# A change to a kernel

A Trainium2 kernel in raw Bass for eight cores. Each change is traced through the code before it is run; then its result is given, and at the end why.

## The inputs

From the reference program:

~~~python
kernel_name = 'mk_sandwich_d1_jaxref_1024_ed3015'
def setup_inputs(seed: int = 0):
    np.random.seed(seed)
    _w = jnp.asarray
    def _L0_attn_setup():
        import jax, jax.numpy as jnp
        import numpy as np
        B, L, C = (2, 4096, 1024)
        H, WIN = (16, 128)
        D = C // H
        key = jax.random.key(seed)
        ks = jax.random.split(key, 9)
        s = 0.02
        return {'x': jax.random.normal(ks[0], (B, L, C), jnp.float32), 'wq': jax.random.normal(ks[1], (C, C), jnp.float32) * s, 'bq': jnp.zeros((C,), jnp.float32), 'wk': jax.random.normal(ks[2], (C, C), jnp.float32) * s, 'bk': jnp.zeros((C,), jnp.float32), 'wv': jax.random.normal(ks[3], (C, C), jnp.float32) * s, 'bv': jnp.zeros((C,), jnp.float32), 'wo': jax.random.normal(ks[4], (C, C), jnp.float32) * s, 'bo': jnp.zeros((C,), jnp.float32)}
    _L0_attn_in = _L0_attn_setup()
    def _L0_ffn_setup():
        import jax, jax.numpy as jnp
        import numpy as np
        B, S, D_MODEL, D_HIDDEN = (4, 2048, 1024, 4096)
        def act_quant(x):
            scale = 127.0 / jnp.clip(jnp.max(jnp.abs(x), axis=-1, keepdims=True), 1e-05)
            return jnp.clip(jnp.round(x * scale), -128, 127) / scale
        def weight_quant(w):
            scale = 1.0 / jnp.clip(jnp.mean(jnp.abs(w)), 1e-05)
            return jnp.clip(jnp.round(w * scale), -1, 1) / scale
        def bit_linear(x, w):
            xq = x + jax.lax.stop_gradient(act_quant(x) - x)
            wq = w + jax.lax.stop_gradient(weight_quant(w) - w)
            return jnp.einsum('bsd,hd->bsh', xq, wq)
        def depthwise_conv1d(x_bcl, w, b):
            y = jax.lax.conv_general_dilated(x_bcl, w, window_strides=(1,), padding=[(1, 1)], dimension_numbers=('NCH', 'OIH', 'NCH'), feature_group_count=x_bcl.shape[1])
            return y + b[None, :, None]
        key = jax.random.key(seed)
        ks = jax.random.split(key, 5)
        lim1 = 1.0 / np.sqrt(D_MODEL)
        lim2 = 1.0 / np.sqrt(D_HIDDEN)
        limc = 1.0 / np.sqrt(3.0)
        return {'x': jax.random.normal(ks[0], (B, S, D_MODEL), dtype=jnp.float32), 'w1': jax.random.uniform(ks[1], (D_HIDDEN, D_MODEL), jnp.float32, -lim1, lim1), 'conv_w': jax.random.uniform(ks[2], (D_HIDDEN, 1, 3), jnp.float32, -limc, limc), 'conv_b': jax.random.uniform(ks[3], (D_HIDDEN,), jnp.float32, -limc, limc), 'w2': jax.random.uniform(ks[4], (D_MODEL, D_HIDDEN), jnp.float32, -lim2, lim2)}
    _L0_ffn_in = _L0_ffn_setup()
    _d = {
        "L0_attn_x": _L0_attn_in["x"],
        "L0_attn_wq": _L0_attn_in["wq"],
        "L0_attn_bq": _L0_attn_in["bq"],
        "L0_attn_wk": _L0_attn_in["wk"],
        "L0_attn_bk": _L0_attn_in["bk"],
        "L0_attn_wv": _L0_attn_in["wv"],
        "L0_attn_bv": _L0_attn_in["bv"],
        "L0_attn_wo": _L0_attn_in["wo"],
        "L0_attn_bo": _L0_attn_in["bo"],
        "L0_ffn_w1": _L0_ffn_in["w1"],
        "L0_ffn_conv_w": _L0_ffn_in["conv_w"],
        "L0_ffn_conv_b": _L0_ffn_in["conv_b"],
        "L0_ffn_w2": _L0_ffn_in["w2"],
    }
    _x0 = _d["L0_attn_x"]
    _d["L0_attn_x"] = jax.random.normal(jax.random.fold_in(jax.random.key(seed), 1), (8, 2048, 1024), dtype=_x0.dtype)
    del _x0
    return _d
~~~

## The kernel

This version passes the check below. Parts that the changes do not touch are left out, as marked.

~~~python
import contextlib
import numpy as np
import concourse.bass as bass
import concourse.mybir as mybir
from concourse.bass_utils import run_bass_kernel_spmd
F32 = mybir.dt.float32
BF16 = mybir.dt.bfloat16
I16 = mybir.dt.int16
F8 = mybir.dt.float8e4
AF = mybir.ActivationFunctionType
ALU = mybir.AluOpType
AXX = mybir.AxisListType.X
T = 2048
D = 1024
NT = T // 128
NC = D // 128
H = 16
NJ = 16
DH = 4096
HCH = 32
TS = 256
NS = T // TS
EPS = 1e-5
def build_nc():
    nc = bass.Bass("TRN2", target_bir_lowering=False,
                   detect_race_conditions=False)
    def din(name, shape):
        return nc.dram_tensor(name, shape, F32, kind="ExternalInput").ap()
# ... lines 29 to 41 left out
    dout = nc.dram_tensor("out", [T, D], F32, kind="ExternalOutput").ap()
    dx2 = nc.dram_tensor("x2sp", [T, D], F32, kind="Internal").ap()
    dw1f = nc.dram_tensor("w1f8", [128, NC * DH], F8, kind="Internal").ap()
    dx3t = nc.dram_tensor("x3tsp", [NT, 128, D], BF16, kind="Internal").ap()
    whole = contextlib.ExitStack()
    def sem(name):
        return whole.enter_context(nc.semaphore(name))
    def sems(name, n):
        return [sem(f"{name}{i}") for i in range(n)]
    def sb(st, name, shape, dt, side=None):
        return st.enter_context(nc.sbuf_tensor(name, shape, dt, side=side))
    def ps(st, name, shape, dt):
        return st.enter_context(nc.psum_tensor(name, shape, dt))
# ... lines 55 to 61 left out
    cws = sb(whole, "cws", [128, 3 * HCH], F32)
    mask01 = sb(whole, "sb_mask01", [128, 384], BF16)
    iden = sb(whole, "sb_iden", [128, 128], BF16)
    idenf = sb(whole, "sb_idenf", [128, 128], F32)
    halves = sb(whole, "sb_halves", [128, 2], F32)
    negC = sb(whole, "negC", [128, H], F32)
    mwc = sb(whole, "mwc", [128, 2], F32)
# ... lines 69 to 71 left out
    ones2 = sb(whole, "ones2", [128, 128], F32)
    mh1 = sb(whole, "mh1", [128, 1], F32)
    NP = H // 2
    LEAD = 24
    NU = NP * NJ
    NG = NP * 8
    VLAG = 5
    SA = 12
# ... lines 80 to 89 left out
    VA = [sb(st1, f"VA{j}", [128, H * 65], BF16) for j in range(NJ)]
    VP = sb(st1, "VP", [128, H * 65], BF16)
    QT = [sb(st1, f"QT{i}", [128, T], BF16) for i in range(2)]
    KT = [sb(st1, f"KT{i}", [128, T], BF16) for i in range(2)]
# ... lines 94 to 131 left out
    NW = 96
# ... lines 133 to 141 left out
    def piece_used(e, k):
        if k < SA:
            e.wait_ge(s_wsA, k + 1)
        else:
            e.wait_ge(s_wdv, k - SA + 1)
# ... lines 147 to 164 left out
        kind, i = slots[r - 2]
# ... lines 166 to 171 left out
    def win(j):
        q0, q1 = (j - 1) * 128, (j + 2) * 128
        c0 = max(0, -q0)
        q0r, q1r = max(q0, 0), min(q1, T)
        return q0r, q1r, c0, c0 + (q1r - q0r)
    mbias3 = mbias.ap().rearrange("p (b q) -> p b q", q=128)
    with nc.Block() as blk:
        @blk.sync
        def _(e):
            def x_load(t):
                if t >= 3:
                    e.wait_ge(s_l1a, t - 2)
                e.dma_start(out=xin[t % 3][:], in_=dx[t * 128:(t + 1) * 128, :]
                            ).then_inc(s_xin[t % 3], 16)
            def w_load(k):
                if k >= 4:
                    piece_used(e, k - 4)
                e.dma_start(out=wst[k % 4][:, :], in_=piece(k)).then_inc(s_wld[k % 4], 16)
            x_load(0)
            e.dma_start(out=idenf[:], in_=diden[:, :]).then_inc(s_idf, 16)
            x_load(1)
            x_load(2)
            e.dma_start(out=bvB[:, :], in_=dbv[0:1, :].partition_broadcast(128)).then_inc(s_bv, 16)
            for dst, src in ((bqs, dbq), (bks, dbk), (cbs, dcb), (cws, dcw), (halves, dhalves)):
                e.dma_start(out=dst[:], in_=src[:, :]).then_inc(s_small, 16)
            for t in range(3, NT):
                if t == 4:
                    e.wait_ge(s_wv, 32)
                x_load(t)
            for k in range(SA):
                w_load(k)
            for k in range(SA, 32 + 4):
                w_load(k)
            def sign_store(k):
                e.wait_ge(s_t3, k + 1)
                e.dma_start(out=dw1f[:, (k // 4) * DH + (k % 4) * 1024:(k // 4) * DH + (k % 4 + 1) * 1024],
                            in_=tern8[k % 4][:, :]).then_inc(s_tst[k % 4], 16)
            for k in range(36, NW):
                w_load(k)
                if k >= 40 and k % 2 == 0:
                    sign_store((k - 40) // 2)
            for k in range(28, 32):
                sign_store(k)
            for i in range(4):
                e.wait_ge(s_tst[i], 16 * 8)
# ... lines 217 to 384 left out
        def _(e):
            def wqk_load(p):
                for name, dst in (("wq", wqs), ("wk", wks)):
                    if p >= 2:
                        e.wait_ge(s_qk, 8 * (p - 2) + 8)
                    e.dma_start(out=dst[p % 2].ap().rearrange("p (i c) -> p i c", i=NC),
                                in_=dw[name].rearrange("(i p) c -> p i c", p=128)[:, :, p * 128:(p + 1) * 128]
                                ).then_inc(s_wqk[p % 2], 16)
            def rstd(t):
                e.wait_ge(s_l1v, t + 1)
                e.tensor_tensor(rs1[t % 2][:, :], ve1[t % 2][:, :], mh1[:, :], ALU.pow).then_inc(s_l1r, 1)
            for i in range(2):
                e.dma_start(out=wvs.ap().rearrange("p (i c) -> p i c", i=NC)[:, 4 * i:4 * i + 4, :],
                            in_=dw["wv"].rearrange("(i p) c -> p i c", p=128)[:, 4 * i:4 * i + 4, :]
                            ).then_inc(s_wv, 16)
            e.wait_ge(s_ones, 1)
            rstd(0)
            rstd(1)
            e.dma_start(out=mask01[:], in_=dmask[:, :]).then_inc(s_mask, 16)
            for t in range(2, NT):
                rstd(t)
                if t == 2:
                    wqk_load(0)
                if t == 4:
                    wqk_load(1)
                if t >= 6:
                    for j in (2 * t - 12, 2 * t - 11):
                        if j < NJ:
                            e.memset(VA[j].ap().rearrange("p (h c) -> p h c", c=65)[:, :, 64:65], 1.0)
            e.memset(VP[:, :], 0.0).then_inc(s_vones, 1)
            e.wait_ge(s_vmm, 32)
            for i in range(2):
                e.dma_start(out=wvs.ap().rearrange("p (i c) -> p i c", i=NC)[:, 4 * i:4 * i + 4, :],
                            in_=dw["wo"].rearrange("(i p) c -> p i c", p=128)[:, 4 * i:4 * i + 4, :]
                            ).then_inc(s_wo, 16)
            for p in range(2, NP):
                wqk_load(p)
            e.wait_ge(s_wo, 32)
# ... lines 423 to 425 left out
            def ownwait(ins):
                nonlocal nv
                ins.then_inc(s_v, 1)
                nv += 1
                e.wait_ge(s_v, nv)
# ... lines 431 to 607 left out
    with nc.Block() as blk:
        @blk.gpsimd
        def _(e):
            e.wait_ge(s_o1, 1)
            for t in range(NT + 1):
                if t < NT:
                    e.wait_ge(s_oaggr, t + 1)
                    e.tensor_tensor(rsA[t % 2][:, :], veA[t % 2][:, :], mh4[:, :], ALU.pow
                                    ).then_inc(s_orr, 1)
                if t >= 1:
                    e.wait_ge(s_x2agg, t)
                    e.tensor_tensor(rsB[(t - 1) % 3][:, :], veB[(t - 1) % 3][:, :], mh4[:, :], ALU.pow
                                    ).then_inc(s_x2rr, 1)
                if t < NT:
                    e.wait_ge(s_y, t + 1)
                    e.wait_ge(s_xre[t % 3], 16 * (t // 3 + 1))
                    if t >= 3:
                        e.wait_ge(s_xc, t - 2)
                        e.wait_ge(s_x2st[t % 3], 16 * (t // 3))
                    e.tensor_tensor(x2f[t % 3][:, :], yat[t % 2][:, :], xre[t % 3][:, :], ALU.add
                                    ).then_inc(s_x2, 1)
                    e.tensor_tensor(dgv[:, 6 * t:6 * t + 6, :], iden6, cw3[:, 6 * t:6 * t + 6, :],
                                    ALU.mult).then_inc(s_dg, 1)
        @blk.sync
        def _(e):
            def x3_store(t):
                e.wait_ge(s_x3ev, t + 1)
                e.dma_start(out=dx3t[t, :, :], in_=x3st[t % 2][:, :]).then_inc(s_x3st[t % 2], 16)
            def x2_store(t):
                e.wait_ge(s_x2, t + 1)
                e.dma_start(out=dx2[t * 128:(t + 1) * 128, :], in_=x2f[t % 3][:, :]
                            ).then_inc(s_x2st[t % 3], 16)
            def x3_load(s):
                for i in range(2):
                    t = 2 * s + i
                    e.wait_ge(s_x3st[t % 2], 16 * (t // 2 + 1))
                    e.dma_start(out=x3w[s].ap().rearrange("p (c n) -> p c n", n=260)[
                                    :, :, 2 + i * 128:2 + (i + 1) * 128],
                                in_=dx3t[t, :, :].rearrange("p (c n) -> p c n", n=128)
                                ).then_inc(s_x3l[s], 16)
            e.dma_start(out=bo2[:, :], in_=dbo[0:1, :].partition_broadcast(2)).then_inc(s_bo, 16)
            for t in range(NT + 3):
                if t < NT:
                    if t >= 3:
                        e.wait_ge(s_x2, t - 2)
                    e.dma_start(out=xre[t % 3][:], in_=dx[t * 128:(t + 1) * 128, :]
                                ).then_inc(s_xre[t % 3], 16)
                if t < 8:
                    e.dma_start(out=w1r[:, t * DH:(t + 1) * DH], in_=dw1f[:, t * DH:(t + 1) * DH]
                                ).then_inc(s_w1, 16)
                if 2 <= t < NT + 2:
                    x2_store(t - 2)
                if t >= 3:
                    x3_store(t - 3)
                if t in (10, 12):
                    x3_load((t - 10) // 2)
            for i in range(2):
                e.wait_ge(s_x3st[i], 16 * (NT // 2))
            for i in range(3):
                e.wait_ge(s_x2st[i], 16 * ((NT - i + 2) // 3))
        @blk.tensor
        def _(e):
            def o_transpose(t):
                if t >= 2:
                    e.wait_ge(s_oev, t - 1)
                for c in range(NC):
                    ins = e.transpose(ptrO[t % 2][:, c * 128:(c + 1) * 128],
                                      B2[t][:, c * 128:(c + 1) * 128], iden[:])
                ins.then_inc(s_otr, 1)
            def x3_transpose(t):
                e.wait_ge(s_x3q, t + 1)
                if t >= 2:
                    e.wait_ge(s_x3ev, t - 1)
                for c in range(NC):
                    ins = e.transpose(ptrX[t % 2][:, c * 128:(c + 1) * 128],
                                      x3q[t % 2][:, c * 128:(c + 1) * 128], iden[:])
                ins.then_inc(s_x3tr, 1)
            o_transpose(0)
            for t in range(NT + 3):
                if t + 1 < NT:
                    o_transpose(t + 1)
                if t < NT:
                    e.wait_ge(s_oev, t + 1)
                    for ofs in range(2):
                        if t >= 2:
                            e.wait_ge(s_y, t - 1)
                        po = po4[2 * (t % 2) + ofs]
                        for c in range(NC):
                            e.matmul(po[:, :], aT[t % 2][:, c * 128:(c + 1) * 128],
                                     wvs[:, c * D + ofs * 512:c * D + (ofs + 1) * 512],
                                     start=(c == 0), stop=False)
                        if t == 0:
                            e.wait_ge(s_brow, 1)
                        ins = e.matmul(po[:, :], ones1[:, :], borow[:, ofs * 512:(ofs + 1) * 512],
                                       start=False, stop=True)
                    ins.then_inc(s_pomm, 1)
                if t >= 3:
                    x3_transpose(t - 3)
        @blk.scalar
        def _(e):
            def o_evac(t):
                e.wait_ge(s_otr, t + 1)
                if t >= 2:
                    e.wait_ge(s_pomm, t - 1)
                e.copy(aT[t % 2][:, :], ptrO[t % 2][:, :]).then_inc(s_oev, 1)
            o_evac(0)
            for t in range(NT + 3):
                if t + 1 < NT:
                    o_evac(t + 1)
                if 1 <= t <= NT:
# ... lines 718 to 720 left out
                    e.activation(out=xcn[(t - 1) % 2][:, :], in_=x2f[(t - 1) % 3][:, :], func=AF.Identity,
                                 bias=agB[(t - 1) % 3][:, 0:1], scale=-1.0).then_inc(s_xc, 1)
                if t < NT:
                    e.wait_ge(s_onb, t + 1)
# ... lines 725 to 731 left out
                if 2 <= t < NT + 2:
# ... lines 733 to 735 left out
                    e.activation(out=x3q[t % 2][:, :], in_=q16[t % 2][:, :], func=AF.Identity, bias=0.0,
                                 scale=dqs[t % 2][:, :]).then_inc(s_x3q, 1)
                if t >= 3:
                    e.wait_ge(s_x3tr, t - 2)
# ... lines 740 to 746 left out
        def _(e):
            nonlocal nv
            def ownwait(ins):
                nonlocal nv
                ins.then_inc(s_v, 1)
                nv += 1
                e.wait_ge(s_v, nv)
            def o_stats(t):
# ... lines 755 to 758 left out
                e.tensor_scalar(out=veA[t % 2][:, :], in0=agA[t % 2][:, 1:2], scalar1=EPS, scalar2=None,
                                op0=ALU.add).then_inc(s_oaggr, 1)
            def x2_stats(t):
                e.wait_ge(s_x2, t + 1)
# ... lines 763 to 765 left out
                e.tensor_scalar(out=veB[t % 3][:, :], in0=agB[t % 3][:, 1:2], scalar1=EPS, scalar2=None,
                                op0=ALU.add).then_inc(s_x2agg, 1)
            def o_bias(t):
                e.wait_ge(s_orr, t + 1)
                e.tensor_scalar(out=nbA[t % 2][:, :], in0=agA[t % 2][:, 0:1], scalar1=-1.0,
                                scalar2=rsA[t % 2][:, :], op0=ALU.mult, op1=ALU.mult).then_inc(s_onb, 1)
            def x3_quant(t):
                e.wait_ge(s_xc, t + 1)
                ownwait(e.reduce_max(amx1[:, :], xcn[t % 2][:, :], axis=AXX, apply_absolute_value=True))
                e.wait_ge(s_x2rr, t + 1)
                ownwait(e.tensor_scalar(out=amx1[:, :], in0=amx1[:, :], scalar1=rsB[t % 3][:, :],
# ... lines 777 to 786 left out
                e.tensor_tensor(q16[t % 2][:, :], xcn[t % 2][:, :], qsc[:, 0:1].to_broadcast([128, D]),
                                ALU.mult).then_inc(s_q16, 1)
            e.memset(mh4[:, :], -0.5)
            e.memset(ones1[:, :], 1.0).then_inc(s_o1, 1)
            e.wait_ge(s_bo, 16)
            ownwait(e.tensor_copy(bohi[:, :], bo2[:, :]))
            ownwait(e.tensor_tensor(bolo[:, :], bo2[:, :], bohi[:, :], ALU.subtract))
            ownwait(e.tensor_scalar(out=bo2[:, :], in0=bohi[:, :], scalar1=idenf[0:2, 0:1], scalar2=None,
                                    op0=ALU.mult))
            e.scalar_tensor_tensor(out=borow[:, :], in0=bolo[:, :], scalar=idenf[0:2, 1:2], in1=bo2[:, :],
                                   op0=ALU.mult, op1=ALU.add).then_inc(s_brow, 1)
            for t in range(NT + 2):
                if t < NT:
# ... lines 800 to 806 left out
    st4.close()
    bwo.close()
    st5 = contextlib.ExitStack()
    Ab = [sb(st5, f"Ab_{i}", [128, 258], BF16) for i in range(4)]
    Hs = sb(st5, "Hs", [128, HCH * TS], F32)
    Hi = [sb(st5, f"Hi_{i}", [128, 4 * TS], I16) for i in range(3)]
    H2q = [sb(st5, f"H2q_{i}", [128, HCH * TS], BF16) for i in range(2)]
    apar = sb(st5, "apar", [128, 5 * TS], F32)
    amx = sb(st5, "amx", [128, TS], F32)
    vmx = sb(st5, "vmx", [128, 2], F32)
    vrc = sb(st5, "vrc", [128, 2], F32)
    dgr = sb(st5, "dgr", [128, TS], F32)
    sxB = sb(st5, "sxB", [128, TS], F32)
    sg = [sb(st5, f"sg_{i}", [128, 2], F32) for i in range(2)]
    sg2 = [sb(st5, f"sg2_{i}", [128, 2], F32) for i in range(2)]
    st24 = sb(st5, "st24", [128, 24], F32)
    ag4 = sb(st5, "ag4", [128, 4], F32)
    vae = sb(st5, "vae", [128, 2], F32)
    mhalf = sb(st5, "mhalf", [128, 2], F32)
    rsq = sb(st5, "rsq", [128, 2], F32)
    rrn = sb(st5, "rrn", [128, 2], F32)
    nbn = sb(st5, "nbn", [128, 2], F32)
    x4b = [sb(st5, f"x4b_{i}", [128, D], F32) for i in range(2)]
    x2re = [sb(st5, f"x2re_{i}", [128, D], F32) for i in range(2)]
    pA = [ps(st5, f"pA_{i}", [128, 512], F32) for i in range(2)]
    pC = [ps(st5, f"pC_{i}", [128, 512], F32) for i in range(2)]
    pM = [ps(st5, f"pM_{i}", [128, 512], F32) for i in range(4)]
    s_x2l = sems("s_x2l", 2)
    s_out = sems("s_out", 2)
# ... lines 836 to 840 left out
     s_pmst, s_vae, s_rsq, s_x2n, s_x4) = (sem(n) for n in (
         "s_amm", "s_aev", "s_cmm", "s_silu", "s_amx", "s_vtr", "s_dgr", "s_bc", "s_sxB",
         "s_hi", "s_h2q", "s_mm2", "s_pmst", "s_vae", "s_rsq", "s_x2n", "s_x4"))
    Hpnc = Hs.ap().rearrange("p (c n) -> p n c", c=HCH)
    NCK = NS * HCH
    sxB4 = sxB.ap().rearrange("p (a q) -> p a q", a=1).to_broadcast([128, 4, TS])
    def dg(k, c):
        return diag[:, (c * 3 + k) * 128:(c * 3 + k + 1) * 128]
    with nc.Block() as blk:
        @blk.sync
        def _(e):
            def x3_load(s):
# ... lines 853 to 887 left out
            for i in range(2):
                e.wait_ge(s_out[i], 16 * NS)
        @blk.tensor
        def _(e):
            def a_chunk(n):
                s, h = n // HCH, n % HCH
                if h == 0:
                    e.wait_ge(s_x3l[s % 2], 32 * (s // 2 + 1))
                    e.wait_ge(s_xhl, s + 1)
                if n >= 2:
                    e.wait_ge(s_aev, n - 1)
                for d in range(NC):
                    ins = e.matmul(pA[n % 2][:, 0:258],
                                   w1r[:, d * DH + h * 128:d * DH + (h + 1) * 128],
                                   x3w[s % 2][:, d * 260 + 1:d * 260 + 259],
                                   start=(d == 0), stop=(d == NC - 1))
                ins.then_inc(s_amm, 1)
            def conv_chunk(n):
                h = n % HCH
                e.wait_ge(s_aev, n + 1)
                if n >= 2:
                    e.wait_ge(s_silu, n - 1)
                if n >= HCH and h == 0:
                    e.wait_ge(s_dgr, n // HCH)
                if n >= HCH and h == 1:
                    e.wait_ge(s_sxB, n // HCH)
                for k in range(3):
                    ins = e.matmul(pC[n % 2][:, 0:TS], dg(k, h),
                                   Ab[n % 4][:, k:k + TS], start=(k == 0), stop=(k == 2))
                ins.then_inc(s_cmm, 1)
            def scale_transposes(s):
                e.wait_ge(s_amx, s + 1)
                e.transpose(pC[0][:, 0:128], amx[:, 0:128], idenf[:])
                e.transpose(pC[0][:, 128:256], amx[:, 128:256], idenf[:]).then_inc(s_vtr, 1)
            def scale_broadcast(s):
                e.wait_ge(s_dgr, s + 1)
                e.matmul(pC[1][:, 0:TS], ones2[:, :], dgr[:, :], start=True, stop=True
                         ).then_inc(s_bc, 1)
            def mm2_chunk(sm, i, h):
                if h % 4 == 0:
                    e.wait_ge(s_h2q, sm * 8 + h // 4 + 1)
                if sm == 0 and i == 0:
                    e.wait_ge(s_w2t, h + 1)
                for ofs in range(2):
                    if h == 0 and sm >= 1:
                        e.wait_ge(s_x4, 4 * (sm - 1) + i * 2 + ofs + 1)
                    ins = e.matmul(
                        pM[i * 2 + ofs][:, :],
                        H2q[sm % 2][:, h * TS + i * 128:h * TS + (i + 1) * 128],
                        w2r[:, h * D + ofs * 512:h * D + (ofs + 1) * 512],
                        start=(h == 0), stop=(h == HCH - 1))
                if h == HCH - 1:
                    ins.then_inc(s_mm2, 1)
# ... lines 941 to 944 left out
            for s in range(NS):
                for h in range(HCH):
                    n = s * HCH + h
                    if n + 2 < NCK:
                        a_chunk(n + 2)
                    conv_chunk(n)
                if s == 0:
                    scale_transposes(0)
                    scale_broadcast(0)
                else:
                    for i in range(2):
                        for h in range(HCH):
                            mm2_chunk(s - 1, i, h)
                            if i == 0 and h == 15:
                                scale_transposes(s)
                            if i == 0 and h == 27:
                                scale_broadcast(s)
            for i in range(2):
                for h in range(HCH):
                    mm2_chunk(NS - 1, i, h)
        @blk.scalar
        def _(e):
            def a_evac(n):
                e.wait_ge(s_amm, n + 1)
                if n >= 4:
                    e.wait_ge(s_cmm, n - 3)
                e.copy(Ab[n % 4][:, :], pA[n % 2][:, 0:258]).then_inc(s_aev, 1)
            a_evac(0)
            a_evac(1)
            for n in range(NCK):
                s, h = n // HCH, n % HCH
                if n + 2 < NCK:
                    a_evac(n + 2)
                e.wait_ge(s_cmm, n + 1)
                if s >= 1:
                    e.wait_ge(s_hi, (s - 1) * 8 + h // 4 + 1)
                e.activation(out=Hs[:, h * TS:(h + 1) * TS],
                             in_=pC[n % 2][:, 0:TS], func=AF.Silu,
                             bias=cbs[:, h:h + 1], scale=mwc[:, 0:1]).then_inc(s_silu, 1)
        @blk.gpsimd
        def _(e):
            def halo_cols(s):
                xw = x3w[s % 2].ap().rearrange("p (c n) -> p n c", n=260)
                if s >= 2:
                    e.wait_ge(s_amm, (s - 1) * HCH)
                if s == 0:
                    e.memset(xw[:, 1, :], 0.0)
                else:
                    e.tensor_copy(xw[:, 1, :], xhr[:, 2 * s - 1, 1, :])
                if s == NS - 1:
                    e.memset(xw[:, 258, :], 0.0).then_inc(s_xhl, 1)
                else:
                    e.tensor_copy(xw[:, 258, :], xhr[:, 2 * s + 2, 0, :]).then_inc(s_xhl, 1)
            halo_cols(0)
            halo_cols(1)
            for sm in range(NS):
                if sm + 2 < NS:
                    halo_cols(sm + 2)
                for i in range(2):
                    e.wait_ge(s_vae, 2 * sm + i + 1)
                    e.tensor_tensor(rsq[:, i:i + 1], vae[:, i:i + 1], mhalf[:, i:i + 1], ALU.pow
                                    ).then_inc(s_rsq, 1)
        @blk.vector
        def _(e):
            nonlocal nv
            def ownwait(ins):
                nonlocal nv
                ins.then_inc(s_v, 1)
                nv += 1
                e.wait_ge(s_v, nv)
            def row_stats(sm, i):
                e.wait_ge(s_mm2, 2 * sm + i + 1)
                for ofs in range(2):
                    k = i * 2 + ofs
                    ins = e.bn_stats(st24[:, k * 6:(k + 1) * 6], pM[k][:, :])
                ownwait(ins)
                ownwait(e.bn_aggr(ag4[:, 2 * i:2 * i + 2], st24[:, 12 * i:12 * i + 12]))
                e.tensor_scalar(out=vae[:, i:i + 1], in0=ag4[:, 2 * i + 1:2 * i + 2],
                                scalar1=sg2[sm % 2][:, i:i + 1], scalar2=EPS, op0=ALU.mult,
                                op1=ALU.add).then_inc(s_vae, 1)
            def row_out(sm, i):
                e.wait_ge(s_rsq, 2 * sm + i + 1)
                ownwait(e.tensor_tensor(rrn[:, i:i + 1], rsq[:, i:i + 1], sg[sm % 2][:, i:i + 1], ALU.mult))
                ownwait(e.tensor_scalar(out=nbn[:, i:i + 1], in0=ag4[:, 2 * i:2 * i + 1], scalar1=-1.0,
                                        scalar2=rrn[:, i:i + 1], op0=ALU.mult, op1=ALU.mult))
                e.wait_ge(s_x2l[i], 16 * (sm + 1))
                e.tensor_scalar(out=x2re[i][:, :], in0=x2re[i][:, :], scalar1=nbn[:, i:i + 1],
                                scalar2=None, op0=ALU.add).then_inc(s_x2n, 1)
                e.wait_ge(s_x2n, 2 * sm + i + 1)
                if sm >= 1:
                    e.wait_ge(s_out[i], 16 * sm)
                for ofs in range(2):
                    e.scalar_tensor_tensor(
                        out=x4b[i][:, ofs * 512:(ofs + 1) * 512], in0=pM[i * 2 + ofs][:, :],
                        scalar=rrn[:, i:i + 1], in1=x2re[i][:, ofs * 512:(ofs + 1) * 512],
                        op0=ALU.mult, op1=ALU.add).then_inc(s_x4, 1)
            def out_rows(sm):
                row_stats(sm, 0)
                if sm < NS - 2:
                    row_stats(sm, 1)
                    row_out(sm, 0)
                else:
                    row_out(sm, 0)
                    row_stats(sm, 1)
                row_out(sm, 1)
            def quant_round(g):
                e.wait_ge(s_hi, g + 1)
                if g >= 16:
                    e.wait_ge(s_mm2, 2 * (g // 8 - 1))
                e.tensor_copy(H2q[(g // 8) % 2][:, (g % 8) * 4 * TS:(g % 8 + 1) * 4 * TS],
                              Hi[g % 3][:, :]).then_inc(s_h2q, 1)
            def w2_signs():
                for k0 in range(0, HCH, 2):
                    for k in (k0, k0 + 1):
                        e.wait_ge(s_w2ld[k % 4], 16 * (k // 4 + 1))
                        if k >= 2:
                            e.wait_ge(s_w2t, k - 1)
                        e.tensor_scalar(out=t16f[k % 2][:, :], in0=wst4[k % 4][:, :],
                                        scalar1=swc[:, 1:2], scalar2=None, op0=ALU.mult
                                        ).then_inc(s_w2r, 1)
                        yield
                    for k in (k0, k0 + 1):
                        e.wait_ge(s_w2r, k + 1)
                        e.tensor_scalar(out=w2r[:, k * D:(k + 1) * D], in0=t16f[k % 2][:, :],
                                        scalar1=1.0, scalar2=-1.0, op0=ALU.min, op1=ALU.max,
                                        saturate=False).then_inc(s_w2t, 1)
                        yield
            e.memset(mhalf[:, :], -0.5)
            signs = w2_signs()
            for s in range(NS):
                for g, (c0, c1) in enumerate(((0, 8), (8, 16), (16, 24), (24, 30), (30, 32))):
                    if g == 4:
                        ownwait(e.tensor_tensor(apar[:, 0:512], apar[:, 0:512], apar[:, 512:1024],
                                                ALU.max))
                        ownwait(e.tensor_tensor(apar[:, 0:256], apar[:, 0:256], apar[:, 256:512],
                                                ALU.max))
                    if s < 2 and g < 4:
                        for _ in range(8):
                            next(signs, None)
                    e.wait_ge(s_silu, s * HCH + c1)
                    ownwait(e.reduce_max(apar[:, g * TS:(g + 1) * TS], Hpnc[:, :, c0:c1], axis=AXX,
                                         apply_absolute_value=True))
                if s >= 1:
                    e.wait_ge(s_vtr, s)
                e.tensor_tensor(amx[:, :], apar[:, 0:256], apar[:, 1024:1280], ALU.max
                                ).then_inc(s_amx, 1)
                e.wait_ge(s_vtr, s + 1)
                ownwait(e.reduce_max(vmx[:, :], pC[0].ap().rearrange("p (a q) -> p a q", q=128)[:, 0:2, :],
                                     axis=AXX))
                ownwait(e.tensor_scalar(out=vmx[:, :], in0=vmx[:, :], scalar1=1e-5, scalar2=None,
                                        op0=ALU.max))
                ownwait(e.reciprocal(vrc[:, :], vmx[:, :]))
                if s >= 1:
                    e.wait_ge(s_bc, s)
                e.tensor_scalar(out=dgr[:, 0:128], in0=idenf[:, :], scalar1=vrc[:, 0:1],
                                scalar2=127.0, op0=ALU.mult, op1=ALU.mult)
                e.tensor_scalar(out=dgr[:, 128:256], in0=idenf[:, :], scalar1=vrc[:, 1:2],
                                scalar2=127.0, op0=ALU.mult, op1=ALU.mult).then_inc(s_dgr, 1)
                ownwait(e.tensor_scalar(out=sg[s % 2][:, :], in0=vmx[:, :], scalar1=mwc[:, 1:2],
                                        scalar2=1.0 / 127.0, op0=ALU.mult, op1=ALU.mult))
                e.tensor_tensor(sg2[s % 2][:, :], sg[s % 2][:, :], sg[s % 2][:, :], ALU.mult)
                e.wait_ge(s_bc, s + 1)
                e.tensor_copy(sxB[:, :], pC[1][:, 0:TS]).then_inc(s_sxB, 1)
                e.wait_ge(s_sxB, s + 1)
                for g in range(8 * s, 8 * s + 8):
                    if g >= 3:
                        e.wait_ge(s_h2q, g - 2)
                    e.tensor_tensor(Hi[g % 3].ap().rearrange("p (a q) -> p a q", q=TS)[:, :, :],
                                    Hs[:, (g % 8) * 4 * TS:(g % 8 + 1) * 4 * TS].rearrange(
                                        "p (a q) -> p a q", q=TS), sxB4, ALU.mult
                                    ).then_inc(s_hi, 1)
                    if g % 8 >= 1:
                        quant_round(g - 1)
                quant_round(8 * s + 7)
                if s == 1:
                    for _ in signs:
                        pass
                    e.wait_ge(s_w2t, HCH)
                if s >= 1:
                    out_rows(s - 1)
            out_rows(NS - 1)
    st5.close()
    ffnw.close()
    b2.close()
    whole.close()
    return nc
_NC_CACHE = {}
def _get_nc():
    key = "nc"
    if key not in _NC_CACHE:
        _NC_CACHE[key] = build_nc()
    return _NC_CACHE[key]
def kernel(L0_attn_x, L0_attn_wq, L0_attn_bq, L0_attn_wk, L0_attn_bk,
# ... lines 1138 to 1140 left out
    B = x.shape[0]
# ... lines 1142 to 1169 left out
~~~

## The check

Each version is built for the chip and then run in the instruction-level simulator with its race detector on. The run must end, and the outputs must be finite and agree with the reference within bounds. A version can fail by a data race, a semaphore race, a deadlock, NaN or inf, wrong values, a read of memory that it has not written, or a refusal by the build. The simulator fills memory that was never written with NaN and refuses most reads of bytes that still belong to an earlier tile. The race detector takes semaphore waits and drains, with what follows from them, as order. Queue order serves between TensorE's matmuls and transposes, except in the row-tile case below; on another engine it does not order a compute instruction's write after an earlier compute instruction's read, whatever the distance. It also counts as data races, when nothing orders them, two engines on one PSUM bank and 32-partition quadrant, reads included; two matmuls from different row tiles of one tiling mode into one bank and quadrant; and two Pool instructions in which different Q7 cores both read or both write the same 16 partitions, the cores being counted from each operand's start partition. A wait on an engine's compute instruction covers its earlier compute instructions. Most reads of SBUF or PSUM bytes last written under another tensor's name are refused, padding included.

## Change 1, to the kernel above

~~~diff
--- before.py
+++ after.py
@@ -1,4 +1,5 @@
 import contextlib
+import itertools
 import numpy as np
 import concourse.bass as bass
 import concourse.mybir as mybir
@@ -21,6 +22,7 @@
 TS = 256
 NS = T // TS
 EPS = 1e-5
+RMAGIC = 12582912.0
 def build_nc():
     nc = bass.Bass("TRN2", target_bir_lowering=False,
                    detect_race_conditions=False)
@@ -807,18 +809,18 @@
     st4.close()
     bwo.close()
     st5 = contextlib.ExitStack()
-    Ab = [sb(st5, f"Ab_{i}", [128, 258], BF16) for i in range(4)]
+    RA = 12
+    Ab = [sb(st5, f"Ab_{i}", [128, 258], BF16) for i in range(RA)]
     Hs = sb(st5, "Hs", [128, HCH * TS], F32)
-    Hi = [sb(st5, f"Hi_{i}", [128, 4 * TS], I16) for i in range(3)]
     H2q = [sb(st5, f"H2q_{i}", [128, HCH * TS], BF16) for i in range(2)]
-    apar = sb(st5, "apar", [128, 5 * TS], F32)
+    apar = sb(st5, "apar", [128, 4 * TS], F32)
     amx = sb(st5, "amx", [128, TS], F32)
     vmx = sb(st5, "vmx", [128, 2], F32)
     vrc = sb(st5, "vrc", [128, 2], F32)
     dgr = sb(st5, "dgr", [128, TS], F32)
     sxB = sb(st5, "sxB", [128, TS], F32)
-    sg = [sb(st5, f"sg_{i}", [128, 2], F32) for i in range(2)]
-    sg2 = [sb(st5, f"sg2_{i}", [128, 2], F32) for i in range(2)]
+    sg = [sb(st5, f"sg_{i}", [128, 2], F32) for i in range(3)]
+    sg2 = [sb(st5, f"sg2_{i}", [128, 2], F32) for i in range(3)]
     st24 = sb(st5, "st24", [128, 24], F32)
     ag4 = sb(st5, "ag4", [128, 4], F32)
     vae = sb(st5, "vae", [128, 2], F32)
@@ -828,8 +830,8 @@
     nbn = sb(st5, "nbn", [128, 2], F32)
     x4b = [sb(st5, f"x4b_{i}", [128, D], F32) for i in range(2)]
     x2re = [sb(st5, f"x2re_{i}", [128, D], F32) for i in range(2)]
-    pA = [ps(st5, f"pA_{i}", [128, 512], F32) for i in range(2)]
-    pC = [ps(st5, f"pC_{i}", [128, 512], F32) for i in range(2)]
+    pA = [ps(st5, f"pA_{i}", [128, 512], F32) for i in range(3)]
+    pC = ps(st5, "pC", [128, 512], F32)
     pM = [ps(st5, f"pM_{i}", [128, 512], F32) for i in range(4)]
     s_x2l = sems("s_x2l", 2)
     s_out = sems("s_out", 2)
@@ -841,11 +843,39 @@
      s_pmst, s_vae, s_rsq, s_x2n, s_x4) = (sem(n) for n in (
          "s_amm", "s_aev", "s_cmm", "s_silu", "s_amx", "s_vtr", "s_dgr", "s_bc", "s_sxB",
          "s_hi", "s_h2q", "s_mm2", "s_pmst", "s_vae", "s_rsq", "s_x2n", "s_x4"))
+    s_cvd = sem("s_cvd")
     Hpnc = Hs.ap().rearrange("p (c n) -> p n c", c=HCH)
     NCK = NS * HCH
     sxB4 = sxB.ap().rearrange("p (a q) -> p a q", a=1).to_broadcast([128, 4, TS])
     def dg(k, c):
         return diag[:, (c * 3 + k) * 128:(c * 3 + k + 1) * 128]
+    def on_pe(n):
+        return n < 2 * HCH or n % 4 == 0
+    pe_count = list(itertools.accumulate(int(on_pe(n)) for n in range(NCK)))
+    def act_order(s):
+        order, todo = [], []
+        for h in range(HCH):
+            order.append(("A", h))
+            if h >= 2 and on_pe(s * HCH + h - 2):
+                order.append(("S", h - 2))
+            if not on_pe(s * HCH + h):
+                todo.append(h)
+            if h >= 8 and h % 2 == 1 and todo:
+                order.append(("S", todo.pop(0)))
+        for h in (HCH - 2, HCH - 1):
+            if on_pe(s * HCH + h):
+                order.append(("S", h))
+        return order + [("S", h) for h in todo]
+    silu_at = [[h for k, h in act_order(s) if k == "S"] for s in range(NS)]
+    def conv_done(e, n):
+        if on_pe(n):
+            e.wait_ge(s_cmm, pe_count[n])
+        else:
+            e.wait_ge(s_cvd, n + 1 - pe_count[n])
+    def silu_done(e, s, hs):
+        e.wait_ge(s_silu, s * HCH + max(silu_at[s].index(h) for h in hs) + 1)
+    def tap(k, h):
+        return cws[:, 3 * h + k:3 * h + k + 1]
     with nc.Block() as blk:
         @blk.sync
         def _(e):
@@ -894,34 +924,33 @@
                 if h == 0:
                     e.wait_ge(s_x3l[s % 2], 32 * (s // 2 + 1))
                     e.wait_ge(s_xhl, s + 1)
-                if n >= 2:
-                    e.wait_ge(s_aev, n - 1)
+                if n >= 3:
+                    e.wait_ge(s_aev, n - 2)
                 for d in range(NC):
-                    ins = e.matmul(pA[n % 2][:, 0:258],
+                    ins = e.matmul(pA[n % 3][:, 0:258],
                                    w1r[:, d * DH + h * 128:d * DH + (h + 1) * 128],
                                    x3w[s % 2][:, d * 260 + 1:d * 260 + 259],
                                    start=(d == 0), stop=(d == NC - 1))
                 ins.then_inc(s_amm, 1)
             def conv_chunk(n):
-                h = n % HCH
+                sl, h = n // HCH, n % HCH
                 e.wait_ge(s_aev, n + 1)
-                if n >= 2:
-                    e.wait_ge(s_silu, n - 1)
-                if n >= HCH and h == 0:
-                    e.wait_ge(s_dgr, n // HCH)
-                if n >= HCH and h == 1:
-                    e.wait_ge(s_sxB, n // HCH)
+                before = [c for c in range(h) if on_pe(sl * HCH + c)]
+                if before:
+                    silu_done(e, sl, before[-1:])
+                elif sl >= 1:
+                    e.wait_ge(s_sxB, sl)
                 for k in range(3):
-                    ins = e.matmul(pC[n % 2][:, 0:TS], dg(k, h),
-                                   Ab[n % 4][:, k:k + TS], start=(k == 0), stop=(k == 2))
+                    ins = e.matmul(pC[:, 0:TS], dg(k, h),
+                                   Ab[n % RA][:, k:k + TS], start=(k == 0), stop=(k == 2))
                 ins.then_inc(s_cmm, 1)
             def scale_transposes(s):
                 e.wait_ge(s_amx, s + 1)
-                e.transpose(pC[0][:, 0:128], amx[:, 0:128], idenf[:])
-                e.transpose(pC[0][:, 128:256], amx[:, 128:256], idenf[:]).then_inc(s_vtr, 1)
+                e.transpose(pC[:, 0:128], amx[:, 0:128], idenf[:])
+                e.transpose(pC[:, 128:256], amx[:, 128:256], idenf[:]).then_inc(s_vtr, 1)
             def scale_broadcast(s):
                 e.wait_ge(s_dgr, s + 1)
-                e.matmul(pC[1][:, 0:TS], ones2[:, :], dgr[:, :], start=True, stop=True
+                e.matmul(pC[:, 256:512], ones2[:, :], dgr[:, :], start=True, stop=True
                          ).then_inc(s_bc, 1)
             def mm2_chunk(sm, i, h):
                 if h % 4 == 0:
@@ -947,17 +976,18 @@
                     n = s * HCH + h
                     if n + 2 < NCK:
                         a_chunk(n + 2)
-                    conv_chunk(n)
-                if s == 0:
-                    scale_transposes(0)
-                    scale_broadcast(0)
-                else:
+                    if n == HCH:
+                        scale_transposes(0)
+                        scale_broadcast(0)
+                    if on_pe(n):
+                        conv_chunk(n)
+                if s >= 1:
                     for i in range(2):
                         for h in range(HCH):
                             mm2_chunk(s - 1, i, h)
-                            if i == 0 and h == 15:
+                            if i == 0 and h == 31:
                                 scale_transposes(s)
-                            if i == 0 and h == 27:
+                            if i == 1 and h == 8:
                                 scale_broadcast(s)
             for i in range(2):
                 for h in range(HCH):
@@ -965,22 +995,30 @@
         @blk.scalar
         def _(e):
             def a_evac(n):
+                sl, h = n // HCH, n % HCH
                 e.wait_ge(s_amm, n + 1)
-                if n >= 4:
-                    e.wait_ge(s_cmm, n - 3)
-                e.copy(Ab[n % 4][:, :], pA[n % 2][:, 0:258]).then_inc(s_aev, 1)
-            a_evac(0)
-            a_evac(1)
-            for n in range(NCK):
-                s, h = n // HCH, n % HCH
-                if n + 2 < NCK:
-                    a_evac(n + 2)
-                e.wait_ge(s_cmm, n + 1)
-                if s >= 1:
-                    e.wait_ge(s_hi, (s - 1) * 8 + h // 4 + 1)
-                e.activation(out=Hs[:, h * TS:(h + 1) * TS],
-                             in_=pC[n % 2][:, 0:TS], func=AF.Silu,
+                if n >= RA:
+                    conv_done(e, n - RA)
+                ins = e.copy(Ab[n % RA][:, :], pA[n % 3][:, 0:258])
+                if not on_pe(n):
+                    e.wait_ge(s_h2q, (sl - 1) * 8 + h // 4 + 1)
+                    ins = e.activation(out=Hs[:, h * TS:(h + 1) * TS], in_=pA[n % 3][:, 1:1 + TS],
+                                       func=AF.Identity, bias=0.0, scale=tap(1, h))
+                ins.then_inc(s_aev, 1)
+            def silu(n):
+                sl, h = n // HCH, n % HCH
+                hx = Hs[:, h * TS:(h + 1) * TS]
+                conv_done(e, n)
+                if on_pe(n) and sl >= 1:
+                    e.wait_ge(s_h2q, (sl - 1) * 8 + h // 4 + 1)
+                e.activation(out=hx, in_=pC[:, 0:TS] if on_pe(n) else hx, func=AF.Silu,
                              bias=cbs[:, h:h + 1], scale=mwc[:, 0:1]).then_inc(s_silu, 1)
+            for s in range(NS):
+                for kind, h in act_order(s):
+                    if kind == "A":
+                        a_evac(s * HCH + h)
+                    else:
+                        silu(s * HCH + h)
         @blk.gpsimd
         def _(e):
             def halo_cols(s):
@@ -997,13 +1035,27 @@
                     e.tensor_copy(xw[:, 258, :], xhr[:, 2 * s + 2, 0, :]).then_inc(s_xhl, 1)
             halo_cols(0)
             halo_cols(1)
-            for sm in range(NS):
-                if sm + 2 < NS:
-                    halo_cols(sm + 2)
-                for i in range(2):
-                    e.wait_ge(s_vae, 2 * sm + i + 1)
-                    e.tensor_tensor(rsq[:, i:i + 1], vae[:, i:i + 1], mhalf[:, i:i + 1], ALU.pow
-                                    ).then_inc(s_rsq, 1)
+            def row_power(sm, i):
+                e.wait_ge(s_vae, 2 * sm + i + 1)
+                e.tensor_tensor(rsq[:, i:i + 1], vae[:, i:i + 1], mhalf[:, i:i + 1], ALU.pow
+                                ).then_inc(s_rsq, 1)
+            def quant_scale(g):
+                e.wait_ge(s_sxB, g // 8 + 1)
+                hx = Hs[:, (g % 8) * 4 * TS:(g % 8 + 1) * 4 * TS].rearrange("p (a q) -> p a q", q=TS)
+                e.tensor_tensor(hx, hx, sxB4, ALU.mult).then_inc(s_hi, 1)
+            for s in range(NS):
+                if s >= 1:
+                    row_power(s - 1, 0)
+                for g in range(8 * s, 8 * s + 3):
+                    quant_scale(g)
+                if s >= 1:
+                    row_power(s - 1, 1)
+                for g in range(8 * s + 3, 8 * s + 8):
+                    quant_scale(g)
+                if s + 2 < NS:
+                    halo_cols(s + 2)
+            row_power(NS - 1, 0)
+            row_power(NS - 1, 1)
         @blk.vector
         def _(e):
             nonlocal nv
@@ -1020,11 +1072,11 @@
                 ownwait(ins)
                 ownwait(e.bn_aggr(ag4[:, 2 * i:2 * i + 2], st24[:, 12 * i:12 * i + 12]))
                 e.tensor_scalar(out=vae[:, i:i + 1], in0=ag4[:, 2 * i + 1:2 * i + 2],
-                                scalar1=sg2[sm % 2][:, i:i + 1], scalar2=EPS, op0=ALU.mult,
+                                scalar1=sg2[sm % 3][:, i:i + 1], scalar2=EPS, op0=ALU.mult,
                                 op1=ALU.add).then_inc(s_vae, 1)
             def row_out(sm, i):
                 e.wait_ge(s_rsq, 2 * sm + i + 1)
-                ownwait(e.tensor_tensor(rrn[:, i:i + 1], rsq[:, i:i + 1], sg[sm % 2][:, i:i + 1], ALU.mult))
+                ownwait(e.tensor_tensor(rrn[:, i:i + 1], rsq[:, i:i + 1], sg[sm % 3][:, i:i + 1], ALU.mult))
                 ownwait(e.tensor_scalar(out=nbn[:, i:i + 1], in0=ag4[:, 2 * i:2 * i + 1], scalar1=-1.0,
                                         scalar2=rrn[:, i:i + 1], op0=ALU.mult, op1=ALU.mult))
                 e.wait_ge(s_x2l[i], 16 * (sm + 1))
@@ -1038,21 +1090,21 @@
                         out=x4b[i][:, ofs * 512:(ofs + 1) * 512], in0=pM[i * 2 + ofs][:, :],
                         scalar=rrn[:, i:i + 1], in1=x2re[i][:, ofs * 512:(ofs + 1) * 512],
                         op0=ALU.mult, op1=ALU.add).then_inc(s_x4, 1)
-            def out_rows(sm):
-                row_stats(sm, 0)
-                if sm < NS - 2:
-                    row_stats(sm, 1)
-                    row_out(sm, 0)
-                else:
-                    row_out(sm, 0)
-                    row_stats(sm, 1)
-                row_out(sm, 1)
+            def conv(n):
+                h = n % HCH
+                hx = Hs[:, h * TS:(h + 1) * TS]
+                e.wait_ge(s_aev, n + 1)
+                ownwait(e.scalar_tensor_tensor(out=hx, in0=Ab[n % RA][:, 0:TS], scalar=tap(0, h),
+                                               in1=hx, op0=ALU.mult, op1=ALU.add))
+                e.scalar_tensor_tensor(out=hx, in0=Ab[n % RA][:, 2:2 + TS], scalar=tap(2, h),
+                                       in1=hx, op0=ALU.mult, op1=ALU.add).then_inc(s_cvd, 1)
             def quant_round(g):
                 e.wait_ge(s_hi, g + 1)
                 if g >= 16:
                     e.wait_ge(s_mm2, 2 * (g // 8 - 1))
-                e.tensor_copy(H2q[(g // 8) % 2][:, (g % 8) * 4 * TS:(g % 8 + 1) * 4 * TS],
-                              Hi[g % 3][:, :]).then_inc(s_h2q, 1)
+                e.tensor_scalar(out=H2q[(g // 8) % 2][:, (g % 8) * 4 * TS:(g % 8 + 1) * 4 * TS],
+                                in0=Hs[:, (g % 8) * 4 * TS:(g % 8 + 1) * 4 * TS], scalar1=RMAGIC,
+                                scalar2=-RMAGIC, op0=ALU.add, op1=ALU.add).then_inc(s_h2q, 1)
             def w2_signs():
                 for k0 in range(0, HCH, 2):
                     for k in (k0, k0 + 1):
@@ -1070,26 +1122,50 @@
                                         saturate=False).then_inc(s_w2t, 1)
                         yield
             e.memset(mhalf[:, :], -0.5)
+            def absmax(s, g):
+                silu_done(e, s, range(8 * g, 8 * g + 8))
+                ownwait(e.reduce_max(apar[:, g * TS:(g + 1) * TS], Hpnc[:, :, 8 * g:8 * g + 8], axis=AXX,
+                                     apply_absolute_value=True))
             signs = w2_signs()
             for s in range(NS):
-                for g, (c0, c1) in enumerate(((0, 8), (8, 16), (16, 24), (24, 30), (30, 32))):
-                    if g == 4:
-                        ownwait(e.tensor_tensor(apar[:, 0:512], apar[:, 0:512], apar[:, 512:1024],
-                                                ALU.max))
-                        ownwait(e.tensor_tensor(apar[:, 0:256], apar[:, 0:256], apar[:, 256:512],
-                                                ALU.max))
-                    if s < 2 and g < 4:
-                        for _ in range(8):
+                convs = [s * HCH + h for h in range(HCH) if not on_pe(s * HCH + h)]
+                if s >= 1:
+                    for g in range(8 * s - 8, 8 * s - 5):
+                        quant_round(g)
+                if s >= 2:
+                    row_stats(s - 2, 1)
+                for k, n in enumerate(convs):
+                    conv(n)
+                    if s >= 1 and k >= 1 and k % 2 == 1 and 3 + k // 2 < 8:
+                        quant_round(8 * s - 5 + k // 2)
+                    if k == 5:
+                        row_out(s - 2, 1)
+                    if n % HCH == 15:
+                        absmax(s, 0)
+                    if n % HCH == 23:
+                        absmax(s, 1)
+                if convs:
+                    absmax(s, 2)
+                else:
+                    for g in range(max(8 * s - 5, 0), 8 * s):
+                        for _ in range(4):
                             next(signs, None)
-                    e.wait_ge(s_silu, s * HCH + c1)
-                    ownwait(e.reduce_max(apar[:, g * TS:(g + 1) * TS], Hpnc[:, :, c0:c1], axis=AXX,
-                                         apply_absolute_value=True))
+                        quant_round(g)
+                    for g in range(3):
+                        for _ in range(11):
+                            next(signs, None)
+                        absmax(s, g)
+                ownwait(e.tensor_tensor(apar[:, 0:256], apar[:, 0:256], apar[:, 256:512], ALU.max))
+                ownwait(e.tensor_tensor(apar[:, 0:256], apar[:, 0:256], apar[:, 512:768], ALU.max))
+                absmax(s, 3)
                 if s >= 1:
                     e.wait_ge(s_vtr, s)
-                e.tensor_tensor(amx[:, :], apar[:, 0:256], apar[:, 1024:1280], ALU.max
+                e.tensor_tensor(amx[:, :], apar[:, 0:256], apar[:, 768:1024], ALU.max
                                 ).then_inc(s_amx, 1)
+                if s >= 1:
+                    row_stats(s - 1, 0)
                 e.wait_ge(s_vtr, s + 1)
-                ownwait(e.reduce_max(vmx[:, :], pC[0].ap().rearrange("p (a q) -> p a q", q=128)[:, 0:2, :],
+                ownwait(e.reduce_max(vmx[:, :], pC.ap().rearrange("p (a q) -> p a q", q=128)[:, 0:2, :],
                                      axis=AXX))
                 ownwait(e.tensor_scalar(out=vmx[:, :], in0=vmx[:, :], scalar1=1e-5, scalar2=None,
                                         op0=ALU.max))
@@ -1100,29 +1176,28 @@
                                 scalar2=127.0, op0=ALU.mult, op1=ALU.mult)
                 e.tensor_scalar(out=dgr[:, 128:256], in0=idenf[:, :], scalar1=vrc[:, 1:2],
                                 scalar2=127.0, op0=ALU.mult, op1=ALU.mult).then_inc(s_dgr, 1)
-                ownwait(e.tensor_scalar(out=sg[s % 2][:, :], in0=vmx[:, :], scalar1=mwc[:, 1:2],
+                ownwait(e.tensor_scalar(out=sg[s % 3][:, :], in0=vmx[:, :], scalar1=mwc[:, 1:2],
                                         scalar2=1.0 / 127.0, op0=ALU.mult, op1=ALU.mult))
-                e.tensor_tensor(sg2[s % 2][:, :], sg[s % 2][:, :], sg[s % 2][:, :], ALU.mult)
+                e.tensor_tensor(sg2[s % 3][:, :], sg[s % 3][:, :], sg[s % 3][:, :], ALU.mult)
                 e.wait_ge(s_bc, s + 1)
-                e.tensor_copy(sxB[:, :], pC[1][:, 0:TS]).then_inc(s_sxB, 1)
-                e.wait_ge(s_sxB, s + 1)
-                for g in range(8 * s, 8 * s + 8):
-                    if g >= 3:
-                        e.wait_ge(s_h2q, g - 2)
-                    e.tensor_tensor(Hi[g % 3].ap().rearrange("p (a q) -> p a q", q=TS)[:, :, :],
-                                    Hs[:, (g % 8) * 4 * TS:(g % 8 + 1) * 4 * TS].rearrange(
-                                        "p (a q) -> p a q", q=TS), sxB4, ALU.mult
-                                    ).then_inc(s_hi, 1)
-                    if g % 8 >= 1:
-                        quant_round(g - 1)
-                quant_round(8 * s + 7)
+                if s >= 1:
+                    e.wait_ge(s_hi, 8 * s)
+                e.tensor_copy(sxB[:, :], pC[:, 256:512]).then_inc(s_sxB, 1)
                 if s == 1:
                     for _ in signs:
                         pass
                     e.wait_ge(s_w2t, HCH)
                 if s >= 1:
-                    out_rows(s - 1)
-            out_rows(NS - 1)
+                    row_out(s - 1, 0)
+            for g in range(8 * NS - 8, 8 * NS - 5):
+                quant_round(g)
+            row_stats(NS - 2, 1)
+            for g in range(8 * NS - 5, 8 * NS):
+                quant_round(g)
+            row_out(NS - 2, 1)
+            for i in range(2):
+                row_stats(NS - 1, i)
+                row_out(NS - 1, i)
     st5.close()
     ffnw.close()
     b2.close()
~~~

### Trace

1. Hunks in order.
- `itertools` import; `RMAGIC = 12582912.0` (1.5·2^23).
- `Ab` grows from 4 to 12 slots; `Hi` goes; `apar` shrinks to 4·TS; `sg`, `sg2` get 3 slots.
- `pA` has 3 banks, `pC` one, `pM` still 4: 8 banks.
- New `s_cvd`, `on_pe`, `pe_count`, `act_order`, `silu_at`, `conv_done`, `silu_done`, `tap`.
- Tensor: `pA[n % 3]`; `conv_chunk` on one `pC`; scale transposes in columns 0:256, broadcast in 256:512; both moved.
- Scalar: `a_evac` also writes the centre tap into `Hs`; order from `act_order`.
- GpSimd: `quant_scale` in place on `Hs`; `row_power` split.
- Vector: `conv`, `quant_round` by magic add, `absmax`, a new slab loop and tail.

2. Space. `Ab` adds 8·516 = 4128 bytes; `Hi` frees 3·2048 = 6144 and `apar` 1024. `sg`/`sg2` add 16. SBUF shrinks; PSUM is exactly eight 2 KiB banks.

3. ACT order. Slabs 0 and 1 are all `on_pe`: A0, A1, A2, S0, A3, S1, ... A31, S29, S30, S31. For s>=2, PE chunks are h = 0, 4, ..., 28 (8 of them). S0 follows A2, S4 follows A6. `todo` gathers 1, 2, 3, 5, ...; S1 comes after A9, S2 after A11, one per odd h from 9 to 31, which is 12 entries. The trailing loop adds nothing from 30, 31. The remaining 12 of 24 follow. At h=9 the order is A9, S1; at h=10 it is A10, S8. Every h appears once, so `s_silu` gains 32 per slab.

4. `Ab` ring and ACT/PE dependence. `a_evac(n)` waits for conv(n-12). In slab 2, A8 (n=72) waits conv 60, whose `pe_count[60]` = 61. PE conv 60 waits silu 59, issued long before. A12 of slab 2 (n=76) waits conv 64, `pe_count[64]` = 65; it is PE's. A13 waits n=65: `s_cvd >= 66-65 = 1`, right.
At n=64 PE `conv_chunk` has `before` empty and waits `s_sxB >= 2`. The ACT stream at that time has A0 (n=64), A1, A2, S0. A1 (non-PE) waits `s_h2q >= (2-1)*8+0+1 = 9`, the first round of slab 1, which needs `quant_scale(8)`, which needs `s_sxB >= 2`. None of this uses later ACT work.

5. Does PE deadlock at slab boundaries? PE order for slab 0: prefix lines 941-944 are left out, presumably a_chunk 0 and 1. h=0: a_chunk(2), conv 0. a_chunk(n+2) waits `s_aev >= n`, i.e. evac n-1. At n=32: a_chunk(34) waits `s_aev >= 32`; ACT A31 precedes S29. Then `scale_transposes(0)` waits `s_amx >= 1`, which needs all 32 silus of slab 0; silu 31 needs conv 31, already issued. ACT then proceeds to A32, A33. Vector at slab 0: `absmax(0..3)`, then amx, then vtr. Good. `scale_broadcast(0)` waits `s_dgr >= 1`; vector passes. Then conv 32 waits `s_sxB >= 1`.
For s=1 after convs: `mm2_chunk(0,0,h)` h=0 waits `s_h2q >= 1`, all 8 by h=28. Vector rounds 0..2 at the start of s=1, then 3..7 in the `else` branch; both before absmax(1). `s_w2t >= h+1`: signs are pulled in s=0 (33 nexts), s=1 (20 + 33), total 86 of 64, so finished before absmax(1,2). Also in s=0 the `max(8*s-5,0)` range is range(0,0), empty. Passes.
`silu(32)` needs `s_h2q >= 1`: vector round 0. `quant_scale(0)` waits `s_sxB >= 1`. Fine.

6. Slab 1 end: `scale_transposes(1)` sits after `mm2_chunk(0,0,31)`. Vector: amx(1), then `row_stats(0,0)` waits `s_mm2 >= 1`: met by that chunk. Then vtr 2, needing the transposes right after. Then `dgr`, `s_bc >= 2`: broadcast after i=1,h=8. Mm2 chunks of i=1 wait `s_x4` only for sm>=1. Then `row_out(0,0)` waits `s_rsq >= 1`: `row_power(0,0)` comes at GpSimd s=1, ahead of `quant_scale(8)`.
GpSimd s=1 then does groups 8, 9, 10, which wait `s_sxB >= 2`. `row_power(0,1)` waits `s_vae >= 2`: vector `row_stats(0,1)` at s=2, after `quant_round(8..10)`. Those need `s_hi` 9..11, provided. Good.
GpSimd's `halo_cols(s+2)` at its end waits `s_amm >= (s+1)*32` for s+2.

7. Is `halo_cols` late? At s=0 it follows `quant_scale(7)`, giving halo 2, with `s_amm >= 32`. PE a_chunk(64) is issued at n=62 in slab 1, before mm2(0); it waits `s_xhl >= 3`. GpSimd s=0 needs only `s_sxB >= 1`. For halo 3: GpSimd s=1 must finish `row_power(0,1)` and groups 8..15; a_chunk(96) is at n=94, slab 2's h=30. `row_power(0,1)` needs vector row_stats(0,1), after rounds 8..10, with mm2(0) done. Groups 11..15 need nothing else. No cycle.

8. Vector in slab s>=2. Rounds 8..10 wait `s_hi`. For g>=16, `s_mm2 >= 2*(g//8-1)`: at s=3, g=16 wants 2, met by slab 0's mm2. `row_stats(0,1)` waits `s_mm2 >= 2`; PE finishes mm2(0) before slab 2 convs. `conv` k=0 is h=1. ACT A1 wants h2q group 8, done. A5 wants group 9 and A9 group 10, done by vector earlier. A13 (h//4=3) wants `s_h2q >= 12` = group 11. Vector rounds group 11 at k=1 (8s-5+0 = 11), conv h=1,2 first. A17 wants group 12: at k=3, h=5. A21 group 13: k=5, h=7. A25 group 14: k=7 (h=10). A29 group 15: k=9 (h=13), 3+4=7<8. Each is issued before the conv that needs the later A. PE silus: S12 wants group 11, likewise. All groups finish by k=9.
ACT waits on conv: S1 after A9, conv h=1 by vector. `a_evac` ring for h>=12 wants conv h-12: A13 needs conv 1, A25 needs conv 13 (k=9). ok.

9. Vector `row_out(s-2,1)` at k=5 waits `s_rsq`: `row_power(s-2,1)` at GpSimd slab s-1, after 3 groups, following `s_vae`. Round at k=1 wants `s_hi` 8(s-1)+4, which lies after that `row_power`, whose `s_vae` precedes. Fine. `absmax(s,0)` at h=15 (k=11) waits silus 0..7: the position of S7 is the sixth todo, after A19. Does ACT reach A19 without vector conv past h=15? A19 needs conv h=7 and group 12; its own evac needs `pA[n%3]` from PE. S1..S7 need convs 1..7. PE S0, S4, S8, S12 and S16 (after A18) need PE convs; PE conv 16 waits `s_aev` for 16 and silu 12. Done. PE runs a_chunk(n+2) with `s_aev >= n`: ACT keeps up. No cycle.
`absmax(s,1)` at h=23 needs silus up to 15. Todo order 1,2,3,5,6,7,9,10,11,13,14,15: S15 is the twelfth, after A31. A31 requires conv 19, before h=23 (order by vector: conv 23 issued then absmax). A29 requires conv 17. A28 requires conv 16 on PE. PE conv 28: S28 after A30. A31's `Hs` wait is group 15, done at h=13. S15 after A31 needs conv 15. So vector stalls but progresses; the rest 17.. follow S30/31 none. PE a_chunk(32 of the next slab) waits evac; fine.

10. Slab s+1 evacs: A of the next slab come after all silus of slab s, needing convs 24..31 from vector after absmax 1. Fine. A0 of slab 3 (n=96) waits conv(84), h=20, PE. A1 waits conv(85).

11. Data races on `Hs`.
- Centre tap: ACT writes `Hs[h]` after `s_h2q` for the group, that is after the round read. `conv` waits `s_aev >= n+1`. The second STT reads the first's output after `ownwait`.
- Its silu reads after `s_cvd`; in-place ACT.
- `absmax` waits `silu_done`; `s_silu` counts in order.
- `quant_scale(g)` writes `Hs` after `s_sxB >= s+1`; the vector copy follows absmax(3) with `ownwait`, and vector order is covered since a wait on an instruction covers earlier ones. GpSimd thereby also follows ACT silus transitively.
- `quant_round` reads after `s_hi`.
- ACT rewrite of `Hs` waits `s_h2q`. Slab 1's silus do this. Good.

12. PSUM bank `pC`. Conv c waits the previous PE silu in that slab. First conv of a slab waits `s_sxB >= sl`, which follows vmx and sxB reads. For sl=0, nothing precedes under this name. The transposes of slab s: writes must follow the last silu reading `pC`. `s_amx` comes after absmax(3), silus 24..31, whose max index covers... for s>=2 that is S31, last. PE S28 precedes. Ordered. Broadcast writes columns 256:512 while vector reads 0:256 by vmx? `s_dgr` follows the vmx read with ownwait. The broadcast has `start=True`, clearing bits, not data, and transposes are already read. Vector reads sxB after `s_bc`. No conflict.
`pA`: a_chunk n waits `s_aev >= n-2`, evac n-3; for non-PE, `s_aev` sits on the second ACT read. Good.

13. ACT own-engine order: the `e.copy` and the Identity both read `pA`; `s_aev` on the latter covers the copy of `Ab`. The `Hs` wait is placed before the Identity. `Ab` overwrite: `conv_done(n-12)` covers the readers.

14. `sg2[s % 3]`: written by `e.tensor_tensor` without a semaphore; read in `row_stats(s,0)` at slab s+1. Between come many ownwaits whose increments cover earlier ones. Write of `sg[(s+3)%3]` follows `row_out(s,1)` at slab s+2, whose reads come before ownwaits. `sg` of slab s is used until slab s+2, which 3 slots cover. In the tail, `row_stats(NS-2,1)` uses slot 6%3=0; slab 7 uses 1. Good.
`ag4`/`st24`/`vae`: `row_stats(s-1,0)` writes the columns of row half 0; the previous `row_out(s-2,0)` read `ag4` earlier, with ownwaits; `st24` is read by `bn_aggr` in `row_stats`, with an ownwait, and `vae` by GpSimd's `row_power`, which `row_out` waits for through `s_rsq`. `rsq` column 0 written by GpSimd after `s_vae`, itself after the previous read. `nbn` is read by the x2re add, then `s_x2n` is waited with `2*sm+i+1`: order of row_out is (0,0),(0,1),(1,0): at s=1 (0,0), at s=2 k=5 (0,1), end (1,0). Monotone. `s_vae` order: (0,0),(0,1),(1,0). Same for `s_rsq`, `s_x4`.
`rrn` last reader is the x4 STT: its next write comes much later, after intervening ownwaits.

15. PE `mm2_chunk(sm>=1)` waits `s_x4 >= 4(sm-1)+2i+ofs+1`. mm2(1,0) starts after slab 2 convs; needs row_out(0,0), done at slab 1's end. mm2(1,1) wants row_out(0,1), at k=5. Good. `pM` bank: `row_stats(sm,0)` reads pM0,1 while PE writes pM2,3; separate banks.

16. 16. Remaining points.
- GpSimd stalls at `row_power(s-1,0)` until vector's `row_stats(s-1,0)`, after absmax(s,3). Is anything needed behind that stall? `quant_scale` of slab s-1 and `halo_cols(s+1)` belong to the previous GpSimd iteration, so no.
- `sxB` rewrite waits `s_hi >= 8*s`, after all earlier GpSimd reads.
- `apar`: the next slab's writes follow the `amx` read through `s_amx`, the PE transposes and `s_vtr`.
- Magic rounding: values reach about 127, so adding and subtracting 12582912 in fp32 leaves the nearest integer, exact in bf16. The Trainium skill says VectorE computes in fp32 internally.
- `tap(k,h)` is column 3h+k, the order `dg` uses. The centre tap reads `pA` columns 1:257, matching `Ab[k:k+TS]` at k=1.
- `pC` reads stay within columns written by conv, transposes or broadcast. The GpSimd multiply touches SBUF only.
- Sign demand is earlier: 33 steps in slab 0 reach k=16, against 32 before. The loads sit in left-out sync lines; if k=16 sits behind an `x3_load` needing slab 0's a_chunks, those do not depend on vector. The order itself is not visible.

17. Tail. Rounds 56..58, `row_stats(6,1)` (`s_mm2 >= 14`), rounds 59..63, `row_out(6,1)` using `row_power(6,1)` after groups 56..58. PE mm2(7,0) needs `s_x4` from `row_out(6,0)`, mm2(7,1) from `row_out(6,1)`. Final `row_power(7,i)` match the loop. No cycle.

18. Weighing: no fault found in the printed lines. The riskiest new access is ACT's early centre-tap write to `Hs` while the prior slab is still being rounded, closed by `e.wait_ge(s_h2q, (sl - 1) * 8 + h // 4 + 1)`. Residual risk is a hang from the sync order of unseen loads. The forecast is a pass.

Verdict before the run: it passes the check (chance of passing: 83 in 100).

### Result

The version passed the check. It also gave the right result on a Trainium2 chip.

## Why change 1 passed

A near version deadlocked:

~~~text
DeadlockException: Deadlock detected!
simulate(): machine quiescent with 5 timeline(s) still parked — deadlock:
  Core 0: DVE waits for ACT, ACT waits for DVE.
  Core 0: DVE is stuck at I-13166 (EventSemaphore, just before kernel.py:1127): s_silu (Sem192) is 44 and must be >= 48. ACT I-11398 (Activation, kernel.py:1014) would add 1, but comes 1 instruction after I-11397, where ACT is stuck; 211 more instructions would add to it.
[cut]
~~~

From that version to this one:

~~~diff
--- before.py
+++ after.py
@@ -1148,11 +1148,12 @@
                     absmax(s, 2)
                 else:
+                    for g in range(max(8 * s - 5, 0), 8 * s):
+                        for _ in range(4):
+                            next(signs, None)
+                        quant_round(g)
                     for g in range(3):
                         for _ in range(11):
                             next(signs, None)
                         absmax(s, g)
-                if s >= 1 and not convs:
-                    for g in range(8 * s - 5, 8 * s):
-                        quant_round(g)
                 ownwait(e.tensor_tensor(apar[:, 0:256], apar[:, 0:256], apar[:, 256:512], ALU.max))
                 ownwait(e.tensor_tensor(apar[:, 0:256], apar[:, 0:256], apar[:, 512:768], ALU.max))
@@ -1189,7 +1190,9 @@
                 if s >= 1:
                     row_out(s - 1, 0)
-            for g in range(8 * NS - 8, 8 * NS):
+            for g in range(8 * NS - 8, 8 * NS - 5):
                 quant_round(g)
             row_stats(NS - 2, 1)
+            for g in range(8 * NS - 5, 8 * NS):
+                quant_round(g)
             row_out(NS - 2, 1)
             for i in range(2):
~~~

The fragile place is slab 1 on VectorE. All slab 1 silus overwrite `Hs`, so each waits `e.wait_ge(s_h2q, (sl - 1) * 8 + h // 4 + 1)`, which only VectorE's `quant_round` raises. The passing version rounds groups 0 to 2 at the slab's start and groups 3 to 7 in the `else` branch, ahead of `absmax(s, g)`.

The near version rounded 3 to 7 after the three `absmax` calls. Then `s_h2q` stops at 3. Silus h = 0 to 11 run, giving `s_silu` = 32 + 12 = 44. Silu h = 12 needs `s_h2q` 4. `absmax(1, 1)` needs 32 + 16 = 48 and holds VectorE, which alone could supply round 3. The message prints exactly 44 and 48, and a DVE–ACT cycle; 1 + 211 pending increments complete 256. The semaphore ACT waits on is not printed, but I-11397 stands one instruction before the Activation that would add to `s_silu`, where `silu` places its `s_h2q` wait, and the message has ACT waiting for DVE.

The near tail held another cycle, not run: `quant_round(59)` needs `s_hi` 60, while GpSimd holds group 59 behind `row_power(6,1)`, which needs `s_vae` 14 from `row_stats(NS - 2, 1)`, issued after round 63. The split tail loop removes it.

Deciding rule, from the code: each engine's waits block its later instructions, so a round must precede any wait that depends on it.

The trace in hindsight. The forecast was right. Step 5 decided it by placing rounds 3..7 "both before absmax(1)". It justified them by the matmuls and tested only silu(32); silu h = 12, which needs `s_h2q` 4 before the 48 count, was not traced. Step 17 put `row_stats(6,1)` before rounds 59..63, which is the tail's safeguard.

False: step 10, "needing convs 24..31 from vector". Chunks 24 and 28 satisfy `n % 4 == 0` and go to TensorE; VectorE does 25, 26, 27, 29, 30, 31. The conclusion stands.

Step 5's "presumably a_chunk 0 and 1" and step 16's sync load order rested on left-out lines; the pass settles the hang doubt for the simulator, and the chip run gave the right result.

To carry over. When a change moves work so that one engine's output is consumed by another before that engine's next wait, compare the count each wait needs with the increments issued ahead of it, at the first slab, a middle slab and the tail.
